# A change to a kernel

A Trainium2 kernel in raw Bass. Each change is traced through the code before it is run; then its result is given, and at the end why.

## The inputs

From the reference program:

~~~python
kernel_name = 'mk_gnn_resnorm_d2_gnn_r32_3a46ba'
~~~

The reference program's inputs, by name, type and shape:

~~~text
x: float32 [50000, 160]
src: int32 [25000]
dst: int32 [25000]
edge_attr_16: float32 [25000, 16]
edge_attr_4: float32 [25000, 4]
edge_attr_64: float32 [25000, 64]
node_vec1: float32 [50000, 1]
L0_gnn_lin1_ws: float32 [64, 64]
L0_gnn_lin1_wv: float32 [32, 32]
L0_gnn_fc_w1: float32 [64, 64]
L0_gnn_fc_w2: float32 [64, 224]
L0_gnn_sc_ws: float32 [64, 96]
L0_gnn_sc_wv: float32 [32, 32]
L0_gnn_lin2_ws: float32 [96, 96]
L0_gnn_lin2_wv: float32 [128, 32]
L1_gnn_Wfc1: float32 [16, 64]
L1_gnn_Wfc2: float32 [64, 192]
L1_gnn_Wsc0: float32 [64, 64]
L1_gnn_Wsc1: float32 [32, 32]
L1_gnn_Wl1_0: float32 [64, 64]
L1_gnn_Wl1_1: float32 [32, 32]
L1_gnn_Wl2_s: float32 [96, 64]
L1_gnn_Wl2_v: float32 [96, 32]
L1_gnn_Wa: float32 [96, 1]
~~~

## The kernel

This version passes the check below. Parts that the changes do not touch are left out, as marked.

~~~python
import math
import numpy as np
import concourse.bass as bass
from concourse import mybir
from contextlib import ExitStack
F32 = mybir.dt.float32
I32 = mybir.dt.int32
ALU = mybir.AluOpType
ACT = mybir.ActivationFunctionType
P = 128
N, E = 50000, 25000
S, V = 64, 32
D = S + 3 * V
M = S + 2 * V
PAIR = 2 * P
NP = -(-E // PAIR)
T = 4
GROUP = T * P
NG = -(-N // GROUP)
N_PAD = NG * GROUP
ROWS = N_PAD + PAIR
H = 64
EPS = 1e-5
WARM = 6
LAYERS = [
    dict(R=64, W=224, SO=96, SG=96, ROW=192, cross=True),
    dict(R=16, W=192, SO=65, SG=64, ROW=162, cross=False),
]
PACK = [("fc1_0", 2 * H), ("fc1_1", 2 * H), ("fc2_0", 224), ("fc2_1", 384),
# ... lines 30 to 36 left out
PACKED = at_
def wait_count(eng, sem, n):
    if not isinstance(n, int) or n > 0:
        eng.wait_ge(sem, n)
def run_stages(eng, base, count, depth, stages, unroll=4):
    assert (count - depth) % unroll == 0
    for k in range(base, base + depth):
        for lag, f in stages:
            if k - lag >= base:
                f(k - lag, k - lag - base, (k - lag) % unroll)
    with eng.Fori(base + depth, base + count - unroll + 1, unroll) as i:
        for r in range(unroll):
            for lag, f in stages:
                f(i + (r - lag), i + (r - lag - base), (base + depth + r - lag) % unroll)
    for k in range(base + count, base + count + depth):
        for lag, f in stages:
            if k - lag < base + count:
                f(k - lag, k - lag - base, (k - lag) % unroll)
def first_of(u, ring):
    return NG + (u - NG) % ring
def landed(j, turn, ring, per=16):
    return (j - turn) * (per // ring) + per
def stored(n, turn, per=16):
    return per * len(range(turn, n, 4))
RING = 8
SHARED = 7
def shared(m):
    return isinstance(m, int) and m >= NG - SHARED
def program(nc, A, out):
    ctx = ExitStack()
    with ctx:
        def sb(name, shape, dt=F32):
            return ctx.enter_context(nc.sbuf_tensor(name, shape, dt))
        def two(name, shape, dt=F32):
            return [sb(f"{name}{u}", shape, dt) for u in range(2)] * (RING // 2)
        def four(name, shape, dt=F32):
            return [sb(f"{name}{u}", shape, dt) for u in range(4)] * (RING // 4)
        def eight(name, shape, dt=F32):
            return [sb(f"{name}{u}", shape, dt) for u in range(RING)]
        def sem(name):
            return ctx.enter_context(nc.semaphore(name))
        def sem4(name):
            return [sem(f"{name}{u}") for u in range(4)] * (RING // 4)
        def dram(name, shape):
            return nc.dram_tensor(name, shape, F32, kind="Internal").ap()
        x1_rows = dram("x1_rows", (N_PAD, D))
        base_rows = dram("base_rows", (N_PAD, D))
        table = [dram(f"table{l}", (ROWS, LAYERS[l]["ROW"])) for l in range(2)]
        ident = sb("ident", [P, P])
        weights = sb("weights", [P, PACKED])
        def packed(name, rows=P):
            return weights[0:rows, PLACE[name]]
        fc1 = [packed("fc1_0"), packed("fc1_1")]
        fc2 = [packed(f"fc2_{l}") for l in range(2)]
# ... lines 91 to 98 left out
        earlier = sb("earlier", [P, PAIR])
# ... lines 100 to 112 left out
        attrT = eight("attrT", [P, P])
# ... lines 114 to 116 left out
        hidT = two("hidT", [P, P])
        hs = two("hs", [P, 2, D + 2 * V])
        mid = two("mid", [P, 2, 352])
# ... lines 120 to 138 left out
        tab2 = [sb(f"tab{h}", [P, 2, T * 192]) for h in range(RING // 2)]
# ... lines 140 to 146 left out
        both = sb("both", [P, 2 * T, 2])
        minus_and_two = sb("minus_and_two", [P, 2, 2 * T])
        norm2 = [sb(f"norm{h}", [P, 2, 2 * T]) for h in range(RING // 2)]
        shift = [norm2[u // 2][:, 0, u % 2 * T:(u % 2 + 1) * T] for u in range(RING)]
        rstd = [norm2[u // 2][:, 1, u % 2 * T:(u % 2 + 1) * T] for u in range(RING)]
        y = four("y", [P, T, D])
        small2 = [sb(f"small{h}", [P, 4, 2, T]) for h in range(RING // 2)]
        W1 = LAYERS[1]["ROW"]
        tab1_2 = [w[:, :, 0:T * W1].rearrange("p g (t c) -> p g t c", c=W1) for w in tab2]
        tab1 = [tab1_2[u // 2][:, u % 2, :, :] for u in range(RING)]
        ps = ctx.enter_context(nc.psum_tensor("ps", [P, 8 * 512], F32))
        def bank(b, n=512):
            return ps[:, b * 512:b * 512 + n]
        xgT_ps = bank(0, 384).rearrange("p (k e) -> p k e", k=3)
        hidT_ps = bank(1)[:, 384:512]
        h_ps = bank(1, 2 * D).rearrange("p (t c) -> p t c", t=2)
        w_ps = [ps[:, 1024:2048].rearrange("p (t c) -> p t c", t=2)[:, :, 0:LAYERS[0]["W"]],
                bank(2, 2 * LAYERS[1]["W"]).rearrange("p (t c) -> p t c", t=2)]
        midT_ps = bank(4, 768).rearrange("p (k e) -> p k e", k=6)
        o_ps = [bank(6, 2 * (L["SO"] + 128)).rearrange("p (t c) -> p t c", t=2) for L in LAYERS]
        sum_ps = [bank(7, 2 * L["ROW"]).rearrange("p (t c) -> p t c", t=2) for L in LAYERS]
        def rows_of(b, n):
            return ps[:, b * 512:(b + 2) * 512].rearrange("p (t c) -> p t c", t=T)[:, :, 0:n]
        n0_ps = [rows_of(2 * u, 192) for u in range(2)]
# ... lines 171 to 178 left out
        s_scaled = sem("weights_scaled")
        s_pconst = sem("pool_constants_made")
        s_step = sem("constants_step")
        s_zero = [sem(f"table{l}_zeroed") for l in range(2)]
        s_src = sem("src_loaded")
        s_attr = [sem(f"attr_loaded{u}") for u in range(RING)]
        s_attr0 = sem("attr_cleared")
        s_drow = sem4("dst_row_loaded")
        s_gather = [sem(f"rows_gathered{u}") for u in range(RING)]
        s_scat = sem4("sums_scattered")
        s_sptick = sem("sp_waited")
        s_atick = sem("act_waited")
        s_dtick = sem("dve_waited")
        s_xz = sem("z_gathered_together")
        s_xgT = sem("xg_turned")
        s_xgTsb = sem("xg_turned_copied")
        s_hid = sem("hidden_done")
        s_hidsb = sem("hidden_copied")
        s_h = sem("h_done")
        s_hs = sem("h_copied")
        s_wd = sem("edge_weights_done")
# ... lines 200 to 202 left out
        s_dot2 = sem("dot_second_sum")
        s_cross = sem("cross_difference")
        s_mid = sem("products_ready")
# ... lines 206 to 264 left out
        for l in range(2):
            SG = LAYERS[l]["SG"]
            v32 = 1 / math.sqrt(32.0)
            scales += [(lin1_m[l][:, 0:S], 1 / 8), (lin1_m[l][:, S:M], v32), (lin1_z[l][:, :], v32),
                       (self_m[l][:, 0:SG], 1 / 8), (self_m[l][:, SG:SG + 2 * V], v32), (self_z[l][:, :], v32)]
        def planes(ap):
            return ap.rearrange("p t (i c) -> p t i c", c=V)
        block = ctx.enter_context(nc.Block())
        @block.sync
        def _(sp):
            sp.dma_start(src_all[:, :], A["src_col"]).then_inc(s_src, 16)
            sp.dma_start(weights[:, :], A["weights"]).then_inc(s_w, 16)
            sp.dma_start(dst_all[:, :], A["dst_col"]).then_inc(s_all, 16)
            sp.dma_start(attr_all[:, :, :].rearrange("p a b -> p (a b)"), A["attr6"]).then_inc(s_all, 16)
            sp.dma_start(a_all[:, :, :].rearrange("p g t -> p (g t)"), A["a_node"]).then_inc(s_all, 16)
            for l in range(2):
                base = l * NP
                def load_attr(j, m, u, early=False):
                    if l == 0 and isinstance(m, int) and 4 <= m < RING and not early:
                        return
                    wait_count(sp, s_hid, j - 7)
                    R2 = 2 * LAYERS[l]["R"]
                    sp.dma_start(attrT[u][0:R2, :], A[f"attrT{l}"][bass.ds(m, 1)].rearrange("a k e -> k (a e)")).then_inc(s_attr[u], 16)
                def load_dst_row(j, m, u):
                    wait_count(sp, s_same, j - 3)
                    sp.dma_start(dst_row[u][:, :], A["dst_row"][bass.ds(m, 1), :].partition_broadcast(P)).then_inc(s_drow[u], 16)
                def clear_table0(j, m, u):
                    if isinstance(m, int) and m == 3:
                        for k in range(4, RING):
                            load_attr(k, k, k, early=True)
                        sp.wait_ge(s_fill, 1)
                        W0 = LAYERS[0]["ROW"]
                        for k in range(25):
                            n = min(2048, ROWS - k * 2048)
                            sp.dma_start(table[0][k * 2048:k * 2048 + n, :].rearrange("(p r) c -> p (r c)", p=P),
                                         zeros[:, 0:n // P * W0]).then_inc(s_zero[0], 16)
                def clear_table1(j, m, u):
                    if not (isinstance(m, int) and m >= NP - 8):
                        sp.wait_ge(s_scat[u % 4], landed(j, u % 4, 4, 32))
                    sp.dma_start(table[1][bass.ds(m * GROUP, GROUP), :].rearrange("(p t) c -> p (t c)", t=T),
                                 zeros[:, 0:T * LAYERS[1]["ROW"]]).then_inc(s_zero[1], 16)
                def load_x1(g, m, u):
                    v = u % 4
                    wait_count(sp, s_bstore[v], landed(g - 4, first_of(v, 4), 4))
                    sp.sem_inc(s_sptick, 1)
                    sp.dma_start(x1g[v][:, :, :].rearrange("p t c -> p (t c)"),
                                 x1_rows[bass.ds(m * GROUP, GROUP), :].rearrange("(p t) c -> p (t c)", t=T)).then_inc(s_x1[v], 32)
                def store_base(g, m, u):
                    v = u % 4
                    sp.wait_ge(s_z1, 2 * (g + 1 - NG))
                    sp.dma_start(base_rows[bass.ds(m * GROUP, GROUP), :].rearrange("(p t) c -> p (t c)", t=T),
                                 x1g[v][:, :, :].rearrange("p t c -> p (t c)")).then_inc(s_bstore[v], 16)
                assert NP == NG
                if l == 1:
                    sp.wait_ge(s_attr0, 1)
                    for u in range(4):
                        sp.wait_ge(s_store[u], stored(NG, u))
                run_stages(sp, base, NP, 10, [(0, load_attr), (0, load_dst_row)] +
                           ([(0, clear_table0), (8, clear_table1)] if l == 0 else [(4, store_base), (0, load_x1)]), RING)
                W = LAYERS[l]["ROW"]
                def load_turned(g, m, u):
                    wait_count(sp, s_xb, g - 7)
                    sp.dma_start(xzT[u][:, :], A["xzT"][bass.ds(m, 1)].rearrange("a k n -> k (a n)")).then_inc(s_nxT[u], 16)
                def load_base(g, m, u):
                    wait_count(sp, s_res, g - 7)
                    sp.sem_inc(s_sptick, 1)
                    sp.dma_start(x1g[u][:, :, :].rearrange("p t c -> p (t c)"),
                                 base_rows[bass.ds(m * GROUP, GROUP), :].rearrange("(p t) c -> p (t c)", t=T)).then_inc(s_base[u], 16)
                def load_table(g, m, u):
                    if isinstance(m, int) and m == 0:
                        for v in range(4):
                            sp.wait_ge(s_scat[v], stored((l + 1) * NP, v, 32))
                    if l == 0:
                        wait_count(sp, s_f, g - 7)
                        sp.sem_inc(s_sptick, 1)
                    wait_count(sp, s_res if l else s_fhalf, g - 7)
                    sp.sem_inc(s_sptick, 1)
                    sp.dma_start(tab2[u // 2][:, u % 2, 0:T * W],
                                 table[l][bass.ds(m * GROUP, GROUP), :].rearrange("(p t) c -> p (t c)", t=T)).then_inc(s_nx[u], 16)
                def store_last():
                    to = x1_rows if l == 0 else out
                    for m in range(NG - SHARED, NG):
                        u = (l * NG + m) % RING
                        sp.wait_ge(s_y, l * NG + m + 1)
                        sp.wait_ge(s_yrest, SHARED * l + m - (NG - SHARED) + 1)
                        sp.dma_start(to[m * GROUP:(m + 1) * GROUP, :].rearrange("(p t) c -> p (t c)", t=T),
                                     y[u][:, :, :].rearrange("p t c -> p (t c)")).then_inc(s_store[u], 16)
# ... lines 352 to 364 left out
        def _(pool):
# ... lines 366 to 376 left out
            for l in range(2):
                rows, width = (A["x_rows"], D + 1) if l == 0 else (x1_rows, D)
                def gather(j):
                    wait_count(pool, s_xgT, j - RING + 1)
                    if l == 0:
                        wait_count(pool, s_ea, j - RING + 1)
                    for t in range(2):
                        at = (j - l * NP) * 2 + t
                        pool.indirect_dma_start(
                            out=xg[j % RING][:, t, 0:width], out_offset=None, in_=rows,
                            in_offset=bass.IndirectOffsetOnAxis(ap=src_all[:, at:at + 1], axis=0)).then_inc(s_gather[j % RING], 16)
                def scatter(j):
# ... lines 389 to 395 left out
                    W = LAYERS[l]["ROW"]
# ... lines 397 to 431 left out
                def factor(g, m, u):
                    if u % 2 == 0:
                        return
                    tt = nc.gpsimd.tensor_tensor
                    h = u // 2
                    q = small2[h]
                    pool.wait_ge(s_q2, g + 1 - NG)
                    tt(q[:, 1, :, :], a_all[:, bass.ds(m - 1, 2), :], q[:, 1, :, :], ALU.mult).then_inc(s_q3, 2)
                    pool.wait_ge(s_q3, g + 1 - NG)
                    tt(q[:, 2, :, :], q[:, 1, :, :], tab1_2[h][:, :, :, 0], ALU.mult).then_inc(s_q4, 2)
                    pool.wait_ge(s_q4, g + 1 - NG)
                    tt(q[:, 3, :, :], q[:, 2, :, :], q[:, 1, :, :], ALU.mult).then_inc(s_q5, 2)
                def tanh_argument(g, m, u):
                    wait_count(pool, s_fhalf, g - 3)
                    pool.sem_inc(s_ptick, 1)
                    pool.wait_ge(s_added, g + 1)
                    pool.sem_inc(s_ptick, 1)
                    half = half_a[:, bass.ds(m, 1), :].rearrange("p g t -> p (g t)").unsqueeze(2).to_broadcast([P, T, V])
                    nc.gpsimd.tensor_tensor(gate[u][:, :, :], tab[u][:, :, S:96], half, ALU.mult).then_inc(s_arg, 1)
                def gated_half(g, m, u):
                    pool.wait_ge(s_scgate, g + 1)
                    pool.sem_inc(s_ptick, 1)
                    wait_count(pool, s_y, g - 7)
                    b = slice(T // 2, T)
                    nc.gpsimd.tensor_tensor(planes(res[u][:, b, S:D]), planes(tab[u][:, b, 96:192]),
                                            gate[u][:, b, :].unsqueeze(2).to_broadcast([P, T // 2, 3, V]), ALU.mult).then_inc(s_fhalf, 1)
# ... lines 458 to 462 left out
        def _(pe):
# ... lines 464 to 466 left out
            for l in range(2):
                L = LAYERS[l]
                SO, R2 = L["SO"], 2 * L["R"]
                def turn_x(j, m, u):
                    pe.wait_ge(s_gather[u], landed(j, u, RING, 32))
                    pe.wait_ge(s_xz, j + 1)
                    wait_count(pe, s_xgTsb, j)
                    for t in range(2):
                        turn(xgT_ps[:, t, :], xg[u][:, t, 0:M], ident[:, :])
                    turn(xgT_ps[0:2 * V, 2, :], xz[u][:, :, :], ident[:, :]).then_inc(s_xgT, 1)
                def hidden(j, m, u):
                    pe.wait_ge(s_attr[u], landed(j, u, RING))
                    wait_count(pe, s_hidsb, j)
                    mm(hidT_ps, fc1[l][:, :], attrT[u][:, :], start=True, stop=True).then_inc(s_hid, 1)
                def first_map(j, m, u):
                    pe.wait_ge(s_xgTsb, j + 1)
                    wait_count(pe, s_hs, j)
                    pe.wait_ge(s_hidsb, j + 1)
                    for t in range(2):
                        mm(h_ps[:, t, 0:M], xgT[u][:, t, :], lin1_m[l][:, :], start=True, stop=True)
                    mm(h_ps[:, :, M:D], xgT[u][:, 2, :], lin1_z[l][:, :], start=True, stop=True).then_inc(s_h, 1)
                def edge_weights(j, m, u):
                    wait_count(pe, s_mid, j)
                    if l == 0:
                        for t in range(2):
                            q = slice(t * H, (t + 1) * H)
                            last = mm(w_ps[0][:, t, :], hidT[u][q, :], fc2[0][q, :], start=True, stop=True)
                    else:
                        last = mm(w_ps[1].rearrange("p t c -> p (t c)"), hidT[u][:, :], fc2[1][:, :], start=True, stop=True)
                    last.then_inc(s_wd, 1)
                def turn_mid(j, m, u):
                    pe.wait_ge(s_mid, j + 1)
                    wait_count(pe, s_midTsb, j)
                    for c in range(2):
                        for t in range(2):
                            last = turn(midT_ps[:, 2 * c + t, :], mid[u][:, t, c * P:(c + 1) * P], ident[:, :])
                    if L["cross"]:
                        for t in range(2):
                            last = turn(midT_ps[0:96, 4 + t, :], mid[u][:, t, 256:352], ident[:, :])
                    last.then_inc(s_midT, 1)
# ... lines 507 to 519 left out
                def sum_pair(j, m, u):
                    pe.wait_ge(s_ms, j + 1)
                    pe.wait_ge(s_mv, j + 1)
                    pe.wait_ge(s_same, j + 1)
                    wait_count(pe, s_sumsb, j)
                    mm(sum_ps[l][:, 0, :], same0[u][:, :], msg[l][u][:, 0, :], start=True, stop=False)
                    mm(sum_ps[l][:, 0, :], same1[u][:, 0:P], msg[l][u][:, 1, :], start=False, stop=True)
                    mm(sum_ps[l][:, 1, :], same1[u][:, P:PAIR], msg[l][u][:, 1, :], start=True, stop=True).then_inc(s_sum, 1)
                def turn1(g, b, u):
                    v = u % 4
                    pe.wait_ge(s_x1[v], landed(g, first_of(v, 4), 4, 32))
                    pe.wait_ge(s_x1z, g + 1 - NG)
                    wait_count(pe, s_nTsb, 2 * (g - NG) + b)
                    for t in range(2):
                        turn(x1T_ps[:, t * P:(t + 1) * P], x1g[v][:, 2 * b + t, 0:M], ident[:, :])
                    turn(z1T_ps, x1z[v][:, 2 * b:2 * b + 2, :], ident[:, :]).then_inc(s_nT, 1)
                def nodes1(g, b, u):
                    v = u % 4
                    pe.wait_ge(s_nTsb, 2 * (g - NG) + b + 1)
                    wait_count(pe, s_z1, 2 * (g - NG) + b)
                    for t in range(2):
                        q = slice((2 * b + t) * P, (2 * b + t + 1) * P)
                        mm(n1_ps[:, t, 0:M], xT[v][:, q], self_m[1][:, :], start=True, stop=True)
                    mm(n1_ps[:, :, M:D], z1T[v][:, b, :], self_z[1][:, 0:2 * V], start=True, stop=True).then_inc(s_n1, 1)
                def turn1a(g, m, u):
                    turn1(g, 0, u)
                def turn1b(g, m, u):
                    turn1(g, 1, u)
                def nodes1a(g, m, u):
                    nodes1(g, 0, u)
                def nodes1b(g, m, u):
                    nodes1(g, 1, u)
# ... lines 552 to 554 left out
                        mm(ps[:, 0:512], ident[:, :], zeros[:, 0:512], start=True, stop=True)
                    pe.wait_ge(s_res, NG)
                if l == 0:
                    run_stages(pe, 0, NP, 10, [(1, first_map), (0, hidden), (1, edge_weights), (0, turn_x),
                                               (3, second_map), (2, turn_mid), (5, sum_pair)], RING)
                else:
                    run_stages(pe, NP, NP, 10, [(1, first_map), (0, hidden), (1, edge_weights), (2, nodes1a), (0, turn_x),
                                                (1, turn1a), (3, second_map), (2, turn_mid), (1, turn1b),
                                                (2, nodes1b), (5, sum_pair)], RING)
                def nodes0(g, m, u):
                    pe.wait_ge(s_nxT[u], landed(g, u, RING))
                    wait_count(pe, s_added, g - 1)
                    o = n0_ps[u]
                    for t in range(T):
                        mm(o[:, t, 0:160], xT[u][:, t * P:(t + 1) * P], self_m[0][:, :], start=True, stop=True)
                    for b in range(2):
                        last = mm(o[:, 2 * b:2 * b + 2, 160:192], zT[u][:, :], self_z[0][:, b * 2 * V:(b + 1) * 2 * V],
                                  start=True, stop=True)
                    last.then_inc(s_np, 1)
                def turn_back(g, m, u):
                    wait_count(pe, s_res, g - 1)
                    for t in range(T):
                        turn(x0_ps[u][:, t, 0:M], xT[u][:, t * P:(t + 1) * P], ident[:, :])
                    for b in range(2):
                        q = slice(b * 2 * V, (b + 1) * 2 * V)
                        last = turn(x0_ps[u][:, 2 * b:2 * b + 2, M:D], zT[u][q, :], ident[q, q])
                    last.then_inc(s_xb, 1)
# ... lines 582 to 587 left out
        def _(act):
            copy = nc.scalar.copy
            for l in range(2):
                L = LAYERS[l]
                SO, W = L["SO"], L["ROW"]
                def copy_h(j, m, u):
                    act.wait_ge(s_h, j + 1)
                    if not (isinstance(j, int) and j == (l + 1) * NP - 1):
                        act.wait_ge(s_hid, j + 2)
                    wait_count(act, s_mid, j - 1)
                    copy(hs[u][:, :, 0:D], h_ps[:, :, :])
                    copy(hs[u][:, :, D:D + 2 * V], h_ps[:, :, S:S + 2 * V]).then_inc(s_hs, 1)
                def hidden_act(j, m, u):
                    act.wait_ge(s_hid, j + 1)
                    wait_count(act, s_wd, j - 1)
                    nc.scalar.activation(hidT[u][:, :], hidT_ps, ACT.Silu).then_inc(s_hidsb, 1)
                def copy_z(j, m, u):
                    act.wait_ge(s_gather[u], landed(j, u, RING, 32))
                    wait_count(act, s_xgT, j - 1)
                    copy(xz[u][:, :, :], xg[u][:, :, M:D]).then_inc(s_xz, 1)
                def copy_xT(j, m, u):
                    act.wait_ge(s_xgT, j + 1)
                    wait_count(act, s_h, j - 1)
                    copy(xgT[u][:, 0:2, :], xgT_ps[:, 0:2, :])
                    copy(xgT[u][0:2 * V, 2, :], xgT_ps[0:2 * V, 2, :]).then_inc(s_xgTsb, 1)
                def copy_message(j, m, u):
                    act.wait_ge(s_o, j + 1)
                    wait_count(act, s_sum, j - 1)
                    copy(msg[l][u][:, :, 0:SO], o_ps[l][:, :, 0:SO]).then_inc(s_ms, 1)
                def copy_midT(j, m, u):
                    act.wait_ge(s_midT, j + 1)
                    wait_count(act, s_o, j - 1)
                    last = copy(midT[u][:, 0:4, :], midT_ps[:, 0:4, :])
                    if L["cross"]:
                        last = copy(midT[u][0:96, 4:6, :], midT_ps[0:96, 4:6, :])
                    last.then_inc(s_midTsb, 1)
                def copy_sums(j, m, u):
                    act.wait_ge(s_sum, j + 1)
                    wait_count(act, s_scat[u % 4], landed(j - 4, u % 4, 4, 32))
                    copy(sums[u][:, :, 0:W], sum_ps[l][:, :, :]).then_inc(s_sumsb, 1)
                def copy_z1(g, m, u):
                    v = u % 4
                    act.wait_ge(s_x1[v], landed(g, first_of(v, 4), 4, 32))
                    wait_count(act, s_nT, 2 * (g - 1 - NG))
                    copy(x1z[v][:, :, :], x1g[v][:, :, M:D]).then_inc(s_x1z, 1)
                def copy_nT(g, b, u):
                    v = u % 4
                    act.wait_ge(s_nT, 2 * (g - NG) + b + 1)
                    wait_count(act, s_n1, 2 * (g - NG - 3) + b)
                    copy(xT[v][:, 2 * b * P:2 * (b + 1) * P], x1T_ps)
                    copy(z1T[v][0:2 * V, b, :], z1T_ps).then_inc(s_nTsb, 1)
                def copy_nTa(g, m, u):
                    copy_nT(g, 0, u)
                def copy_nTb(g, m, u):
                    copy_nT(g, 1, u)
                if l == 0:
                    run_stages(act, 0, NP, 10, [(0, copy_z), (1, copy_h), (0, hidden_act), (0, copy_xT),
                                                (3, copy_message), (2, copy_midT), (5, copy_sums)], RING)
                else:
                    run_stages(act, NP, NP, 10, [(0, copy_z), (1, copy_h), (0, hidden_act), (0, copy_xT),
                                                 (1, copy_nTa), (3, copy_message), (2, copy_midT), (0, copy_z1),
                                                 (1, copy_nTb), (5, copy_sums)], RING)
                def gates(g, m, u):
                    act.wait_ge(s_added, g + 1)
                    wait_count(act, s_y, g - 7)
                    for t in range(T):
                        a = a_all[:, bass.ds(m, 1), t:t + 1].rearrange("p g t -> p (g t)")
                        last = nc.scalar.activation(res[u][:, t, 0:S], tab[u][:, t, 0:S], ACT.Silu, scale=a)
                    last.then_inc(s_silu, 1)
                    act.wait_ge(s_arg, g + 1)
                    nc.scalar.activation(gate[u][:, :, :], gate[u][:, :, :], ACT.Tanh).then_inc(s_gate, 1)
                def normalise(g, m, u):
                    act.wait_ge(s_shift, g + 1)
                    wait_count(act, s_store[u], landed(g - 4, u % 4, 4))
                    for t in range(T // 2 if shared(m) else T):
                        last = nc.scalar.activation(y[u][:, t, :], res[u][:, t, :], ACT.Identity,
                                                    scale=rstd[u][:, t:t + 1], bias=shift[u][:, t:t + 1])
                    last.then_inc(s_y, 1)
                def store(g, m, u):
                    if shared(m):
                        return
                    act.wait_ge(s_y, g + 1)
                    act.sem_inc(s_atick, 1)
                    to = x1_rows if l == 0 else out
                    act.dma_start(to[bass.ds(m * GROUP, GROUP), :].rearrange("(p t) c -> p (t c)", t=T),
                                  y[u][:, :, :].rearrange("p t c -> p (t c)")).then_inc(s_store[u], 16)
                run_stages(act, l * NG, NG, 10 if l else 18, ([(8, normalise), (9, store), (0, gates)] if l == 0 else [(9, store), (8, normalise)]), RING)
        @block.vector
        def _(dve):
# ... lines 677 to 688 left out
            dve.wait_ge(s_pconst, 1)
            nc.vector.tensor_scalar(half_a[:, :, :], a_all[:, :, :], 0.5, None, ALU.mult).then_inc(s_half, 1)
            nc.vector.tensor_copy(dst_f[:, :], dst_all[:, :]).then_inc(s_dstf, 1)
            dve.wait_ge(s_dstf, 1)
            tt(to_spare[:, :], spare_row[:, :, :].rearrange("p j t -> p (j t)"), dst_f[:, :], ALU.subtract).then_inc(s_tsp, 1)
            dve.wait_ge(s_tsp, 1)
            for l in range(2):
                L = LAYERS[l]
                SO = L["SO"]
                def scale_attr(j, m, u):
                    dve.wait_ge(s_gather[u], landed(j, u, RING, 32))
                    at = bass.ds(m * 2, 2)
                    a = xg[u][:, :, D:D + 1].to_broadcast([P, 2, 6])
                    tt(ea_all[:, at, :], attr_all[:, at, :], a, ALU.mult).then_inc(s_ea, 1)
                def products(j, m, u):
                    dve.wait_ge(s_hs, j + 1)
                    if l == 0:
                        dve.wait_ge(s_ea, j + 1)
                    wait_count(dve, s_midT, j - 1)
                    h, w, o = hs[u], w_ps[l], mid[u]
                    hv = h[:, :, S:D + 2 * V].rearrange("p t (i c) -> p t i c", c=V)
                    def comp(k):
                        return ea_all[:, bass.ds(m * 2, 2), k:k + 3].unsqueeze(3).to_broadcast([P, 2, 3, V])
                    def e0(t):
                        return ea_all[:, bass.ds(m * 2 + t, 1), 0:1].rearrange("p a b -> p (a b)")
                    tt(planes(prod[u][:, :, :]), hv[:, :, 0:3, :], comp(1), ALU.mult).then_inc(s_prod, 1)
                    if L["cross"]:
                        tt(planes(crossA[u][:, :, :]), hv[:, :, 1:4, :], comp(3), ALU.mult)
                        tt(planes(crossB[u][:, :, :]), hv[:, :, 2:5, :], comp(2), ALU.mult)
                    dve.wait_ge(s_prod, j + 1)
                    last = tt(dot[u][:, :, :], prod[u][:, :, 0:V], prod[u][:, :, V:2 * V], ALU.add)
                    last.then_inc(s_dot1, 1)
                    dve.wait_ge(s_wd, j + 1)
                    tt(o[:, :, 192:256], h[:, :, 0:S], w[:, :, 64:128], ALU.mult)
                    for t in range(2):
                        stt(o[:, t, 0:S], h[:, t, 0:S], e0(t), w[:, t, 0:S], ALU.mult, ALU.mult)
                    dve.wait_ge(s_dot1, j + 1)
                    tt(dot[u][:, :, :], dot[u][:, :, :], prod[u][:, :, 2 * V:3 * V], ALU.add).then_inc(s_dot2, 1)
                    if L["cross"]:
# ... lines 728 to 733 left out
                    if L["cross"]:
                        dve.wait_ge(s_cross, j + 1)
                        last = tt(planes(o[:, :, 256:352]), planes(crossA[u][:, :, :]),
                                  w[:, :, 192:224].unsqueeze(2).to_broadcast([P, 2, 3, V]), ALU.mult)
                    last.then_inc(s_mid, 1)
                def message_vectors(j, m, u):
                    dve.wait_ge(s_ms, j + 1)
                    wait_count(dve, s_sum, j - 1)
                    e1 = ea_all[:, bass.ds(m * 2, 2), 1:4].unsqueeze(3).to_broadcast([P, 2, 3, V])
                    p32 = o_ps[l][:, :, SO + 3 * V:SO + 4 * V].unsqueeze(2).to_broadcast([P, 2, 3, V])
                    tt(planes(pe1[u][:, :, :]), p32, e1, ALU.mult).then_inc(s_pe1, 1)
                def message_sum(j, m, u):
                    dve.wait_ge(s_pe1, j + 1)
                    tt(msg[l][u][:, :, SO:SO + 3 * V], pe1[u][:, :, :], o_ps[l][:, :, SO:SO + 3 * V], ALU.add).then_inc(s_mv, 1)
                def compare(j, m, u):
                    dve.wait_ge(s_drow[u], landed(j, u % 4, 4))
                    wait_count(dve, s_sum, j - 3)
                    def dst(t):
                        return dst_f[:, bass.ds(m * 2 + t, 1)]
                    nc.vector.tensor_scalar(same0[u][:, :], dst_row[u][:, 0:P], dst(0), None, ALU.is_equal)
                    nc.vector.tensor_scalar(same1[u][:, :], dst_row[u][:, :], dst(1), None, ALU.is_equal).then_inc(s_same, 1)
                def mark_later(j, m, u):
                    dve.wait_ge(s_same, j + 1)
                    dve.sem_inc(s_dtick, 1)
                    ttr = nc.vector.tensor_tensor_reduce
                    ttr(out=junk[:, 0:P], in0=same0[u][:, :], in1=earlier[:, P:PAIR], scale=1.0, scalar=0.0,
                        op0=ALU.mult, op1=ALU.max, accum_out=is_later[u][:, 0:1])
                    ttr(out=junk[:, P:], in0=same1[u][:, :], in1=earlier[:, :], scale=1.0, scalar=0.0,
                        op0=ALU.mult, op1=ALU.max, accum_out=is_later[u][:, 1:2]).then_inc(s_later, 1)
                def step_rows(j, m, u):
                    dve.wait_ge(s_later, j + 1)
                    tt(step[u][:, :], is_later[u][:, :], to_spare[:, bass.ds(m * 2, 2)], ALU.mult).then_inc(s_stepd, 1)
                def choose_rows(j, m, u):
                    dve.wait_ge(s_stepd, j + 1)
                    at = bass.ds(m * 2, 2)
                    tt(row_all[:, at], step[u][:, :], dst_f[:, at], ALU.add).then_inc(s_row, 1)
                def add_self(g, m, b, u):
                    v = u % 4
                    dve.wait_ge(s_n1, 2 * (g - NG) + b + 1)
                    for t in range(2):
                        a = a_all[:, bass.ds(m, 1), 2 * b + t:2 * b + t + 1].rearrange("p g t -> p (g t)")
                        last = stt(x1g[v][:, 2 * b + t, :], n1_ps[:, t, :], a, x1g[v][:, 2 * b + t, :], ALU.mult, ALU.add)
                    last.then_inc(s_z1, 1)
                def add_self_a(g, m, u):
                    add_self(g, m, 0, u)
                def add_self_b(g, m, u):
                    add_self(g, m, 1, u)
                if l == 0:
                    run_stages(dve, 0, NP, 10, [
                        (4, message_vectors), (0, scale_attr), (2, compare), (4, message_sum), (2, mark_later),
                        (1, products), (2, step_rows), (3, choose_rows)], RING)
                else:
                    run_stages(dve, NP, NP, 10, [
                        (4, message_vectors), (2, compare), (4, message_sum), (2, add_self_a), (1, products), (2, add_self_b)], RING)
                if l == 0:
                    dve.wait_ge(s_hid, NP)
                    for u in range(RING):
                        last = nc.vector.memset(attrT[u][:, :], 0.0)
                    last.then_inc(s_attr0, 1)
                def add_table(g, m, u):
                    dve.wait_ge(s_np, g + 1)
                    dve.wait_ge(s_nx[u], landed(g, u, RING))
                    tt(tab[u][:, :, :], n0_ps[u], tab[u][:, :, :], ALU.add).then_inc(s_added, 1)
                def scale_gates(g, m, u):
                    dve.wait_ge(s_gate, g + 1)
                    half = half_a[:, bass.ds(m, 1), :].rearrange("p g t -> p (g t)").unsqueeze(2).to_broadcast([P, T, V])
                    stt(gate[u][:, :, :], gate[u][:, :, :], 1.0, half, ALU.add, ALU.mult).then_inc(s_scgate, 1)
                def gated0(g, m, u):
                    dve.wait_ge(s_scgate, g + 1)
                    wait_count(dve, s_y, g - 7)
                    a = slice(0, T // 2)
                    tt(planes(res[u][:, a, S:D]), planes(tab[u][:, a, 96:192]),
                       gate[u][:, a, :].unsqueeze(2).to_broadcast([P, T // 2, 3, V]), ALU.mult).then_inc(s_f, 1)
                def residual0(g, m, u):
                    dve.wait_ge(s_f, g + 1)
                    dve.sem_inc(s_dtick, 1)
                    dve.wait_ge(s_fhalf, g + 1)
                    dve.sem_inc(s_dtick, 1)
                    dve.wait_ge(s_xb, g + 1)
                    dve.wait_ge(s_silu, g + 1)
                    tt(res[u][:, :, :], res[u][:, :, :], x0_ps[u], ALU.add).then_inc(s_res, 1)
                def normalise_rest(g, m, u):
                    if shared(m):
                        dve.wait_ge(s_shift, g + 1)
                        dve.wait_ge(s_store[u], landed(g - 4, u % 4, 4))
                        for t in range(T // 2, T):
                            last = nc.vector.tensor_scalar(y[u][:, t, :], res[u][:, t, :], rstd[u][:, t:t + 1], shift[u][:, t:t + 1],
                                                           ALU.mult, ALU.add)
                        last.then_inc(s_yrest, 1)
                def mean_factor(g, m, u):
                    if u % 2 == 0:
                        return
                    h = u // 2
                    q = small2[h]
                    for v in (u - 1, u):
                        dve.wait_ge(s_nx[v], landed(g + v - u, v, RING))
                    nc.vector.tensor_scalar(q[:, 0, :, :], tab1_2[h][:, :, :, 161], 1.0, None, ALU.max).then_inc(s_q1, 2)
                    dve.wait_ge(s_q1, g + 1 - NG)
                    nc.vector.reciprocal(q[:, 1, :, :], q[:, 0, :, :]).then_inc(s_q2, 2)
                def table_row1(g, m, u):
                    dve.wait_ge(s_base[u], landed(g, first_of(u, RING), RING))
                    dve.wait_ge(s_q5, g + 1 - NG)
                    wait_count(dve, s_y, g - 7)
                    for t in range(T):
                        last = stt(res[u][:, t, :], tab1[u][:, t, 1:161], small2[u // 2][:, 3, u % 2, t:t + 1], x1g[u][:, t, :],
                                   ALU.mult, ALU.add)
                    last.then_inc(s_res, 1)
                def stats_of(g, m, u):
                    dve.wait_ge(s_res, g + 1)
                    wait_count(dve, s_shift, g - 6 - u % 2)
                    for t in range(T):
                        last = nc.vector.bn_stats(stats[u][:, t, :], res[u][:, t, :])
                    last.then_inc(s_bn, 1)
# ... lines 847 to 850 left out
def weights_of(g):
    w = np.zeros((P, PACKED), np.float32)
    def put(name, row, col, block):
        at = PLACE[name].start + col
        w[row:row + block.shape[0], at:at + block.shape[1]] = block
    for l, (w1, w2, l1s, l1v, scs, scv) in enumerate([
            ("L0_gnn_fc_w1", "L0_gnn_fc_w2", "L0_gnn_lin1_ws", "L0_gnn_lin1_wv", "L0_gnn_sc_ws", "L0_gnn_sc_wv"),
            ("L1_gnn_Wfc1", "L1_gnn_Wfc2", "L1_gnn_Wl1_0", "L1_gnn_Wl1_1", "L1_gnn_Wsc0", "L1_gnn_Wsc1")]):
        R, SG, SO = LAYERS[l]["R"], LAYERS[l]["SG"], LAYERS[l]["SO"]
# ... lines 860 to 880 left out
def kernel(**inputs):
# ... lines 882 to 891 left out
    def edges(v, fill=0):
        p = np.full((NP * PAIR,) + v.shape[1:], fill, v.dtype)
        p[:E] = v
        return p.reshape((NP, 2, P) + v.shape[1:])
# ... lines 896 to 911 left out
    aps = {k[3:]: nc.dram_tensor(k, v.shape, mybir.dt.from_np(v.dtype), kind="ExternalInput").ap()
           for k, v in arrays.items()}
    out = nc.dram_tensor("out_rows", (N_PAD, D), F32, kind="ExternalOutput").ap()
# ... lines 915 to 919 left out
~~~

## The check

Each version is built for the chip and then run in the instruction-level simulator with its race detector on. The run must end, and the outputs must be finite and agree with the reference within bounds. A version can fail by a data race, a semaphore race, a deadlock, NaN or inf, wrong values, a read of memory that it has not written, or a refusal by the build. The simulator fills memory that was never written with NaN and refuses most reads of bytes that still belong to an earlier tile.

## Change 1, to the kernel above

~~~diff
--- before.py
+++ after.py
@@ -81,6 +81,7 @@
             return nc.dram_tensor(name, shape, F32, kind="Internal").ap()
         x1_rows = dram("x1_rows", (N_PAD, D))
         base_rows = dram("base_rows", (N_PAD, D))
+        w1_rows = dram("w1_rows", (NP * P, 2 * 192))
         table = [dram(f"table{l}", (ROWS, LAYERS[l]["ROW"])) for l in range(2)]
         ident = sb("ident", [P, P])
         weights = sb("weights", [P, PACKED])
@@ -151,6 +152,12 @@
         rstd = [norm2[u // 2][:, 1, u % 2 * T:(u % 2 + 1) * T] for u in range(RING)]
         y = four("y", [P, T, D])
         small2 = [sb(f"small{h}", [P, 4, 2, T]) for h in range(RING // 2)]
+        def flat(ap):
+            return ap.rearrange("p a b -> p (a b)")
+        w1_made, w1_read = [[flat(tab2[h + u // 4][:, :, :])[:, u % 4 * 384:(u % 4 + 1) * 384].rearrange("p (t c) -> p t c", t=2)
+                             for u in range(RING)] for h in (0, 2)]
+        attr1T = [flat(y[u // 4][:, :, :])[0:2 * LAYERS[1]["R"], u % 4 * P:(u % 4 + 1) * P] for u in range(RING)]
+        hid1T = [flat(y[2][:, :, :])[:, u % 2 * P:(u % 2 + 1) * P] for u in range(RING)]
         W1 = LAYERS[1]["ROW"]
         tab1_2 = [w[:, :, 0:T * W1].rearrange("p g (t c) -> p g t c", c=W1) for w in tab2]
         tab1 = [tab1_2[u // 2][:, u % 2, :, :] for u in range(RING)]
@@ -159,9 +166,11 @@
             return ps[:, b * 512:b * 512 + n]
         xgT_ps = bank(0, 384).rearrange("p (k e) -> p k e", k=3)
         hidT_ps = bank(1)[:, 384:512]
+        hid1T_ps = bank(0)[:, 384:512]
         h_ps = bank(1, 2 * D).rearrange("p (t c) -> p t c", t=2)
-        w_ps = [ps[:, 1024:2048].rearrange("p (t c) -> p t c", t=2)[:, :, 0:LAYERS[0]["W"]],
-                bank(2, 2 * LAYERS[1]["W"]).rearrange("p (t c) -> p t c", t=2)]
+        w_banks = ps[:, 1024:2048].rearrange("p (t c) -> p t c", t=2)
+        w_ps = w_banks[:, :, 0:LAYERS[0]["W"]]
+        w1_ps = w_banks[:, :, 256:256 + LAYERS[1]["W"]]
         midT_ps = bank(4, 768).rearrange("p (k e) -> p k e", k=6)
         o_ps = [bank(6, 2 * (L["SO"] + 128)).rearrange("p (t c) -> p t c", t=2) for L in LAYERS]
         sum_ps = [bank(7, 2 * L["ROW"]).rearrange("p (t c) -> p t c", t=2) for L in LAYERS]
@@ -182,7 +191,11 @@
         s_zero = [sem(f"table{l}_zeroed") for l in range(2)]
         s_src = sem("src_loaded")
         s_attr = [sem(f"attr_loaded{u}") for u in range(RING)]
-        s_attr0 = sem("attr_cleared")
+        s_hid1 = sem("hidden1_done")
+        s_hid1sb = sem("hidden1_copied")
+        s_w1 = sem("edge_weights1_copied")
+        s_w1store = sem4("edge_weights1_stored")
+        s_w1load = sem4("edge_weights1_loaded")
         s_drow = sem4("dst_row_loaded")
         s_gather = [sem(f"rows_gathered{u}") for u in range(RING)]
         s_scat = sem4("sums_scattered")
@@ -280,11 +293,28 @@
             for l in range(2):
                 base = l * NP
                 def load_attr(j, m, u, early=False):
-                    if l == 0 and isinstance(m, int) and 4 <= m < RING and not early:
+                    if isinstance(m, int) and 4 <= m < RING and not early:
                         return
                     wait_count(sp, s_hid, j - 7)
-                    R2 = 2 * LAYERS[l]["R"]
-                    sp.dma_start(attrT[u][0:R2, :], A[f"attrT{l}"][bass.ds(m, 1)].rearrange("a k e -> k (a e)")).then_inc(s_attr[u], 16)
+                    if not isinstance(m, int):
+                        sp.sem_inc(s_sptick, 1)
+                    wait_count(sp, s_hid1, j - 7)
+                    if not isinstance(m, int):
+                        sp.sem_inc(s_sptick, 1)
+                    sp.dma_start(attrT[u][:, :], A["attrT0"][bass.ds(m, 1)].rearrange("a k e -> k (a e)")).then_inc(s_attr[u], 16)
+                    sp.dma_start(attr1T[u], A["attrT1"][bass.ds(m, 1)].rearrange("a k e -> k (a e)")).then_inc(s_attr[u], 16)
+                def store_weights1(j, m, u):
+                    wait_count(sp, s_w1store[u], landed(j - 4, u % 4, 4))
+                    sp.sem_inc(s_sptick, 1)
+                    sp.wait_ge(s_w1, j + 1)
+                    sp.sem_inc(s_sptick, 1)
+                    sp.dma_start(w1_rows[bass.ds(m * P, P), :], w1_made[u].rearrange("p t c -> p (t c)")).then_inc(s_w1store[u], 16)
+                def load_weights1(j, m, u):
+                    wait_count(sp, s_mid, j - 7)
+                    sp.sem_inc(s_sptick, 1)
+                    wait_count(sp, s_w1load[u], landed(j - 4, first_of(u % 4, 4), 4))
+                    sp.sem_inc(s_sptick, 1)
+                    sp.dma_start(w1_read[u].rearrange("p t c -> p (t c)"), w1_rows[bass.ds(m * P, P), :]).then_inc(s_w1load[u], 16)
                 def load_dst_row(j, m, u):
                     wait_count(sp, s_same, j - 3)
                     sp.dma_start(dst_row[u][:, :], A["dst_row"][bass.ds(m, 1), :].partition_broadcast(P)).then_inc(s_drow[u], 16)
@@ -316,11 +346,15 @@
                                  x1g[v][:, :, :].rearrange("p t c -> p (t c)")).then_inc(s_bstore[v], 16)
                 assert NP == NG
                 if l == 1:
-                    sp.wait_ge(s_attr0, 1)
                     for u in range(4):
                         sp.wait_ge(s_store[u], stored(NG, u))
-                run_stages(sp, base, NP, 10, [(0, load_attr), (0, load_dst_row)] +
-                           ([(0, clear_table0), (8, clear_table1)] if l == 0 else [(4, store_base), (0, load_x1)]), RING)
+                if l == 0:
+                    run_stages(sp, 0, NP, 10, [(0, load_attr), (0, load_dst_row), (0, clear_table0), (5, store_weights1),
+                                               (8, clear_table1)], RING)
+                    for u in range(4):
+                        sp.wait_ge(s_w1store[u], stored(NP, u))
+                else:
+                    run_stages(sp, NP, NP, 10, [(0, load_weights1), (0, load_dst_row), (4, store_base), (0, load_x1)], RING)
                 W = LAYERS[l]["ROW"]
                 def load_turned(g, m, u):
                     wait_count(sp, s_xb, g - 7)
@@ -471,28 +505,34 @@
                     pe.wait_ge(s_gather[u], landed(j, u, RING, 32))
                     pe.wait_ge(s_xz, j + 1)
                     wait_count(pe, s_xgTsb, j)
+                    if l == 0:
+                        pe.wait_ge(s_attr[u], landed(j, u, RING, 32))
+                        wait_count(pe, s_hid1sb, j)
+                        mm(hid1T_ps, fc1[1][0:2 * LAYERS[1]["R"], :], attr1T[u], start=True, stop=True).then_inc(s_hid1, 1)
                     for t in range(2):
                         turn(xgT_ps[:, t, :], xg[u][:, t, 0:M], ident[:, :])
                     turn(xgT_ps[0:2 * V, 2, :], xz[u][:, :, :], ident[:, :]).then_inc(s_xgT, 1)
                 def hidden(j, m, u):
-                    pe.wait_ge(s_attr[u], landed(j, u, RING))
+                    pe.wait_ge(s_attr[u], landed(j, u, RING, 32))
                     wait_count(pe, s_hidsb, j)
-                    mm(hidT_ps, fc1[l][:, :], attrT[u][:, :], start=True, stop=True).then_inc(s_hid, 1)
+                    mm(hidT_ps, fc1[0][:, :], attrT[u][:, :], start=True, stop=True).then_inc(s_hid, 1)
                 def first_map(j, m, u):
                     pe.wait_ge(s_xgTsb, j + 1)
                     wait_count(pe, s_hs, j)
-                    pe.wait_ge(s_hidsb, j + 1)
+                    if l == 0:
+                        pe.wait_ge(s_hidsb, j + 1)
                     for t in range(2):
                         mm(h_ps[:, t, 0:M], xgT[u][:, t, :], lin1_m[l][:, :], start=True, stop=True)
                     mm(h_ps[:, :, M:D], xgT[u][:, 2, :], lin1_z[l][:, :], start=True, stop=True).then_inc(s_h, 1)
                 def edge_weights(j, m, u):
                     wait_count(pe, s_mid, j)
-                    if l == 0:
-                        for t in range(2):
-                            q = slice(t * H, (t + 1) * H)
-                            last = mm(w_ps[0][:, t, :], hidT[u][q, :], fc2[0][q, :], start=True, stop=True)
-                    else:
-                        last = mm(w_ps[1].rearrange("p t c -> p (t c)"), hidT[u][:, :], fc2[1][:, :], start=True, stop=True)
+                    pe.wait_ge(s_hid1sb, j + 1)
+                    wait_count(pe, s_w1, j)
+                    for t in range(2):
+                        mm(w1_ps[:, t, :], hid1T[u], fc2[1][:, t * 192:(t + 1) * 192], start=True, stop=True)
+                    for t in range(2):
+                        q = slice(t * H, (t + 1) * H)
+                        last = mm(w_ps[:, t, :], hidT[u][q, :], fc2[0][q, :], start=True, stop=True)
                     last.then_inc(s_wd, 1)
                 def turn_mid(j, m, u):
                     pe.wait_ge(s_mid, j + 1)
@@ -558,7 +598,7 @@
                     run_stages(pe, 0, NP, 10, [(1, first_map), (0, hidden), (1, edge_weights), (0, turn_x),
                                                (3, second_map), (2, turn_mid), (5, sum_pair)], RING)
                 else:
-                    run_stages(pe, NP, NP, 10, [(1, first_map), (0, hidden), (1, edge_weights), (2, nodes1a), (0, turn_x),
+                    run_stages(pe, NP, NP, 10, [(1, first_map), (2, nodes1a), (0, turn_x),
                                                 (1, turn1a), (3, second_map), (2, turn_mid), (1, turn1b),
                                                 (2, nodes1b), (5, sum_pair)], RING)
                 def nodes0(g, m, u):
@@ -592,7 +632,7 @@
                 SO, W = L["SO"], L["ROW"]
                 def copy_h(j, m, u):
                     act.wait_ge(s_h, j + 1)
-                    if not (isinstance(j, int) and j == (l + 1) * NP - 1):
+                    if l == 0 and not (isinstance(j, int) and j == NP - 1):
                         act.wait_ge(s_hid, j + 2)
                     wait_count(act, s_mid, j - 1)
                     copy(hs[u][:, :, 0:D], h_ps[:, :, :])
@@ -601,6 +641,15 @@
                     act.wait_ge(s_hid, j + 1)
                     wait_count(act, s_wd, j - 1)
                     nc.scalar.activation(hidT[u][:, :], hidT_ps, ACT.Silu).then_inc(s_hidsb, 1)
+                def hidden1_act(j, m, u):
+                    act.wait_ge(s_hid1, j + 1)
+                    act.wait_ge(s_xgT, j + 1)
+                    wait_count(act, s_wd, j - 1)
+                    nc.scalar.activation(hid1T[u], hid1T_ps, ACT.Silu).then_inc(s_hid1sb, 1)
+                def copy_weights1(j, m, u):
+                    act.wait_ge(s_wd, j + 1)
+                    wait_count(act, s_w1store[u], landed(j - RING, u % 4, 4))
+                    copy(w1_made[u], w1_ps).then_inc(s_w1, 1)
                 def copy_z(j, m, u):
                     act.wait_ge(s_gather[u], landed(j, u, RING, 32))
                     wait_count(act, s_xgT, j - 1)
@@ -641,10 +690,10 @@
                 def copy_nTb(g, m, u):
                     copy_nT(g, 1, u)
                 if l == 0:
-                    run_stages(act, 0, NP, 10, [(0, copy_z), (1, copy_h), (0, hidden_act), (0, copy_xT),
-                                                (3, copy_message), (2, copy_midT), (5, copy_sums)], RING)
+                    run_stages(act, 0, NP, 10, [(0, copy_z), (1, copy_h), (0, hidden_act), (0, copy_xT), (0, hidden1_act),
+                                                (3, copy_message), (2, copy_midT), (1, copy_weights1), (5, copy_sums)], RING)
                 else:
-                    run_stages(act, NP, NP, 10, [(0, copy_z), (1, copy_h), (0, hidden_act), (0, copy_xT),
+                    run_stages(act, NP, NP, 10, [(0, copy_z), (1, copy_h), (0, copy_xT),
                                                  (1, copy_nTa), (3, copy_message), (2, copy_midT), (0, copy_z1),
                                                  (1, copy_nTb), (5, copy_sums)], RING)
                 def gates(g, m, u):
@@ -705,7 +754,7 @@
                     if l == 0:
                         dve.wait_ge(s_ea, j + 1)
                     wait_count(dve, s_midT, j - 1)
-                    h, w, o = hs[u], w_ps[l], mid[u]
+                    h, w, o = hs[u], w1_read[u] if l else w_ps, mid[u]
                     hv = h[:, :, S:D + 2 * V].rearrange("p t (i c) -> p t i c", c=V)
                     def comp(k):
                         return ea_all[:, bass.ds(m * 2, 2), k:k + 3].unsqueeze(3).to_broadcast([P, 2, 3, V])
@@ -718,7 +767,10 @@
                     dve.wait_ge(s_prod, j + 1)
                     last = tt(dot[u][:, :, :], prod[u][:, :, 0:V], prod[u][:, :, V:2 * V], ALU.add)
                     last.then_inc(s_dot1, 1)
-                    dve.wait_ge(s_wd, j + 1)
+                    if l == 0:
+                        dve.wait_ge(s_wd, j + 1)
+                    else:
+                        dve.wait_ge(s_w1load[u], landed(j, first_of(u % 4, 4), 4))
                     tt(o[:, :, 192:256], h[:, :, 0:S], w[:, :, 64:128], ALU.mult)
                     for t in range(2):
                         stt(o[:, t, 0:S], h[:, t, 0:S], e0(t), w[:, t, 0:S], ALU.mult, ALU.mult)
@@ -785,11 +837,6 @@
                 else:
                     run_stages(dve, NP, NP, 10, [
                         (4, message_vectors), (2, compare), (4, message_sum), (2, add_self_a), (1, products), (2, add_self_b)], RING)
-                if l == 0:
-                    dve.wait_ge(s_hid, NP)
-                    for u in range(RING):
-                        last = nc.vector.memset(attrT[u][:, :], 0.0)
-                    last.then_inc(s_attr0, 1)
                 def add_table(g, m, u):
                     dve.wait_ge(s_np, g + 1)
                     dve.wait_ge(s_nx[u], landed(g, u, RING))
~~~

### Trace

1. The diff, in order.
- DRAM: adds `w1_rows`, (98·128, 384).
- SBUF aliases: `w1_made` is tab2[0..1], `w1_read` is tab2[2..3], `attr1T` is y[0..1] partitions 0:32, `hid1T` is y[2].
- PSUM: `hid1T_ps` is bank 0 columns 384:512. `w_ps` is banks 2 and 3 columns 0:224, and `w1_ps` is the same two banks, columns 256:448.
- Semaphores: `s_attr0` goes; `s_hid1`, `s_hid1sb`, `s_w1`, `s_w1store`, `s_w1load` come.
- SP: `load_attr` loads both layers' attributes; new `store_weights1` (lag 5, layer 0) and `load_weights1` (lag 0, layer 1).
- PE: a matmul in `turn_x`, two more in `edge_weights`; layer 1 loses `hidden` and `edge_weights`.
- ACT: new `hidden1_act`, `copy_weights1`.
- DVE: `products` reads `w1_read` in layer 1; the attrT memset goes.

2. Sizes of the aliases. Each tab2 row flattens to 2·768 = 1536 elements; four slots of 384 fill exactly 1536. A y row is 4·160 = 640; four slots of 128 end at 512, and `hid1T` ends at 256. `w1_ps` ends at 448 of 512, so each half stays inside its bank. All fit.

3. Attribute counts. Each load adds 16 twice to `s_attr[u]`. `landed(j, u, RING, 32)` gives 32 at j=0 and (8-0)·4+32 = 64 at j=8. Can trip 8 overwrite slot 0 early? It waits `s_hid` ≥ 1 and `s_hid1` ≥ 1, the two matmuls that read slot 0. Trips 4 to 7 are issued in `clear_table0` with no wait needed. A middle trip, j=50, needs both counts at 43. Closed by the two `wait_count` lines.

4. Does removing the attrT clear leave stale rows? Layer 0 has R2 = 128, so `attrT[u][:, :]` is fully loaded. The layer 1 matmul reads exactly 32 rows of `attr1T` and of `fc1[1]`. The `sp.wait_ge(s_attr0, 1)` leaves with its only printed increment.

5. Bank 0. PE writes `hid1T_ps`, then the turns into `xgT_ps`. ACT's `hidden1_act` waits on `s_hid1` and also `s_xgT` ≥ j+1, so PE has left the bank. The next `turn_x` waits `s_xgTsb` ≥ j and `s_hid1sb` ≥ j before its first write. ACT alone reads this bank. Ordered.

6. `hid1T` has two slots. `hidden1_act(j)` waits `s_wd` ≥ j-1, so `edge_weights(j-2)`, reader of that slot, has ended. `edge_weights(j)` waits `s_hid1sb` ≥ j+1 before reading. Closed.

7. The store ring. `store_weights1(j)` waits its own semaphore at `landed(j-4, u%4, 4)`: at j=4 that is 16, store 0. One store per semaphore is in flight, so the counts are unambiguous. `copy_weights1(8)` waits 16, store 0 landed, and reuses slot 0. In the first dynamic trip, j=5, u=5: `landed(1, 1, 4)` = 16. The end waits `stored(98, u)` cover every store before node loading overwrites tab2 and before layer 1 reads `w1_rows`.

8. Layer 1 loads. j=98 has u=2; `first_of(2, 4)` = 98, so the previous-load wait is 0 and `products` waits 16. j=102 waits 16 and then makes 32. Slot reuse at j=106 waits `s_mid` ≥ 99, that is `products(98)`. The last loads are consumed before `s_scat` reaches its final count, on which `load_table` waits at m=0. The earlier layer 0 readers of tab2 are ahead of SP's `s_store` waits. Sound.

9. Deadlock. At PE trip k, `edge_weights(k-1)` needs `hidden1_act(k-1)` and `copy_weights1(k-2)`, both on ACT trip k-1. That ACT trip needs `hidden(k-1)`, `turn_x(k-1)` and `turn_mid(k-3)`, all on PE trip k-1. SP at trip 8 needs `copy_weights1(3)`, ACT trip 4, fed by attributes already loaded. No printed cycle. 98-10 = 88 is a multiple of 8. In layer 1, `copy_h` drops its `s_hid` wait and `first_map` drops `s_hidsb`; bank 1 then holds no `hidT_ps` traffic.

10. Banks 2 and 3 between matmuls. `edge_weights(j+1)` waits `wait_count(pe, s_mid, j)` and `wait_count(pe, s_w1, j)` with its own index, so both readers of the former trip are finished. PE against the readers is ordered, and every matmul there uses start=True with no later accumulation.

11. Banks 2 and 3 between the two readers. `edge_weights(j)` raises `s_wd` to j+1. DVE `products(j)` then does `dve.wait_ge(s_wd, j + 1)` and reads `w_ps` in banks 2 and 3. ACT `copy_weights1(j)` does `act.wait_ge(s_wd, j + 1)` and reads `w1_ps` in the same two banks, on all 128 partitions. Does anything order the two?

12. Search for an edge ACT to DVE. `products(j)` waits `s_hs` ≥ j+1, from `copy_h(j)`, which stands before `copy_weights1(j)` in ACT trip j+1; it also waits `s_ea`, `s_midT` ≥ j-1, `s_wd` and DVE's own sums. None is `s_w1` ≥ j+1. With j=0, `products(0)` can run as soon as `copy_h(0)` and `edge_weights(0)` finish.

13. Search for an edge DVE to ACT. Before `copy_weights1(j)`, ACT trip j+1 waits `s_mid` ≥ j-1 in `copy_h(j)`, `s_xgT` ≥ j+2 and `s_hid1` ≥ j+2 for the next pair, and `s_midT` ≥ j in `copy_midT(j-1)`. PE's `turn_x(j+1)` follows `edge_weights(j)` but does not wait on `s_mid` ≥ j+1. At j=0 none of these requires `products(0)`. At j=50 the newest product implied is 49. So the pair is unordered on every trip of layer 0.

14. Do reads alone matter? The Trainium skill, on the PSUM page, says that two engines on one bank and quadrant at once raise a collision, ScalarE read with VectorE read included, even at disjoint columns, and that colliding readers mostly get wrong data. The printed kernel keeps such readers apart in bank 6: `message_vectors` waits `s_ms`, the end of ACT's copy, although its columns differ. Banks 2 and 3 have no such wait.

15. Weighing. Buffers, counts, ring slots and the DRAM round trip close. What remains is the unordered pair `copy(w1_made[u], w1_ps)` against the `w` reads in `products`, present from the first pair of edges. Values need not differ in the simulator, but its race detector covers bank conflicts. The doubt is whether it counts two reads as a conflict. Forecast: a PSUM bank conflict between ACT and DVE on banks 2 and 3.

Verdict before the run: it fails with a data race (chance of passing: 30 in 100).

### Result

The version failed with a data race.

~~~text
PsumBankConflict: PSUM bank conflict (core 0): Activation READ(ps) and the earlier DVE READ(ps) both use PSUM bank 2, partitions 0-31, and nothing orders them: the earlier instruction is DVE instruction #53 and engine Activation is only synchronized with DVE instructions through #36.
Prior Instruction I-9974 : DVE TensorTensor wait:S[dot_second_sum]>=1 out=[dt.float32@mid0_set+64:[[704, 128], [352, 2], [1, 32]]] in=[dt.float32@dot0_set:[[64, 128], [1, 64]], dt.float32@ps_set+1184:[[4096, 128], [512, 2], [1, 32]]] op=AluOpType.mult 
Current Instruction I-7704 : ACT TensorCopy wait:S[edge_weights_done]>=1 out=[dt.float32@tab0_set:[[1536, 128], [1, 384]]] in=[dt.float32@ps_set+1280:[[4096, 128], [512, 2], [1, 192]]]  update:S[edge_weights1_copied]++1
~~~

## Trying a fix

Steps 11 to 13 found this pair: I-9974 is a `w_ps` read in `products(0)`, I-7704 is `copy_weights1(0)`, whose `s_wd` wait of 1 orders it after PE only. The copy must wait for `s_mid`, which already implies `s_wd`, so that wait is replaced.

~~~diff
--- before.py
+++ after.py
@@ -648,5 +648,5 @@
                     nc.scalar.activation(hid1T[u], hid1T_ps, ACT.Silu).then_inc(s_hid1sb, 1)
                 def copy_weights1(j, m, u):
-                    act.wait_ge(s_wd, j + 1)
+                    act.wait_ge(s_mid, j + 1)
                     wait_count(act, s_w1store[u], landed(j - RING, u % 4, 4))
                     copy(w1_made[u], w1_ps).then_inc(s_w1, 1)
~~~

`products(j)` raises `s_mid` after its last `w` read, so the copy follows DVE and, through it, PE. `edge_weights(j+1)` still waits `s_w1`, which keeps `products(j+1)` behind the copy. The new risk is a cycle, but `products(j)` needs only `copy_h(j)` and earlier ACT work, all ahead of the copy. SP stores at lag 5 leave room. A second fault hidden by the early stop is the larger doubt. Chance of passing: 82 in 100.

The patched version passed the check.

The run confirms that one changed wait removes the conflict without a deadlock; it was not run on a chip. It cures the fault, and gives up the overlap of `copy_weights1(j)` with `products(j)`. Among ACT's stages, `products(j)` does need only `copy_h(j)` and earlier ones; it also waits `s_ea`, `s_midT` and `s_wd`, and `edge_weights(j)` behind `s_wd` waits `s_w1` ≥ j, which is the copy before this one. The line of I-9974 is itself left out; its `s_dot2` wait of 1, its input `dot0` and its output `mid0` place it in `products(0)`. No other printed place needs mending.

## Why change 1 failed

The deciding rule is stated by the message and by the Trainium skill's PSUM page: two engines may not use one bank and quadrant unordered, two reads included, even at different columns.

In the kernel before the change, DVE was the only printed reader of banks 2 and 3 in the layer 0 edge loop, and `wait_count(pe, s_mid, j)` held PE back.

On a chip, the fault does harm if the two reads overlap: that page measures the error and wrong data for ScalarE and VectorE reads.

The trace in hindsight. The forecast of a failure was right. Steps 11 to 13 decided it by finding no edge either way between the two readers, and step 14 supplied the rule.

One step is too wide. Step 5 says "ACT alone reads this bank"; bank 0 is also `n0_ps[0]`, which DVE `add_table` reads in layer 0's node phase. The words hold for the layer 0 edge loop, which is all the step needs.

The recounted numbers hold: 64 at j=8, 16 at j=4, `first_of(2, 4)` = 98, `s_mid` ≥ 99 at j=106, 88 = 11·8.

The first result settles step 15's doubt: the checker counts two reads as a conflict. The patched version's pass agrees with step 15 that the unordered pair was what remained. Some waits are not printed, among them those of `second_map`, so that no edge orders the pair rests on the message as well as on the printed lines.

To carry over. When a change packs a second PSUM result into the unused columns of a bank, in the same quadrants, and gives it to another engine, check for an order, direct or through other waits, between the two readers as well as between each reader and the matmul; a common wait on the producer orders neither reader against the other.
